# A change to a kernel

A Trainium2 kernel in raw Bass. Each change is traced through the code before it is run; then its result is given, and at the end why.

## The inputs

From the reference program:

~~~python
kernel_name = 'mk_decoder_postln_d4_seqx_r8_6c4b97'
~~~

The reference program's inputs, by name, type and shape:

~~~text
x: float32 [128, 64, 128]
ctx_1024: float32 [128, 64, 128]
itok_Bx1xSx1_0_63: int32 [128, 1, 64, 1]
mask_BxS2_ik0: int32 [128, 64]
L0_attn_wq: float32 [128, 128]
L0_attn_wk: float32 [128, 128]
L0_attn_wv: float32 [128, 128]
L0_attn_wo: float32 [128, 128]
L0_xattn_q_norm_w: float32 [8]
L0_xattn_k_norm_w: float32 [8]
L0_xattn_proj_w: float32 [128, 128]
L0_xattn_proj_b: float32 [128]
L0_ffn_router_weight: float32 [128, 8]
L0_ffn_w1: float32 [8, 128, 352]
L0_ffn_w2: float32 [8, 176, 128]
L1_attn_Wq: float32 [1024, 128]
L1_attn_Wk: float32 [256, 128]
L1_attn_Wv: float32 [256, 128]
L1_attn_Wo: float32 [128, 1024]
L1_xattn_Wq: float32 [128, 128]
L1_xattn_bq: float32 [128]
L1_xattn_Wk: float32 [128, 128]
L1_xattn_bk: float32 [128]
L1_xattn_Wv: float32 [128, 128]
L1_xattn_bv: float32 [128]
L1_xattn_Wo: float32 [128, 128]
L1_xattn_bo: float32 [128]
L1_ffn_in_proj_w: float32 [384, 128]
L1_ffn_in_proj_b: float32 [384]
L1_ffn_out_proj_w: float32 [128, 128]
L1_ffn_out_proj_b: float32 [128]
L1_ffn_ln1_g: float32 [128]
L1_ffn_ln1_b: float32 [128]
L1_ffn_ln2_g: float32 [128]
L1_ffn_ln2_b: float32 [128]
L1_ffn_w_group: float32 [128, 4]
L1_ffn_b_group: float32 [4]
L1_ffn_w_expert: float32 [4, 128, 2]
L1_ffn_b_expert: float32 [4, 2]
L1_ffn_w1: float32 [8, 128, 256]
L1_ffn_b1: float32 [8, 256]
L1_ffn_w2: float32 [8, 256, 128]
L1_ffn_b2: float32 [8, 128]
L2_attn_Wq: float32 [128, 128]
L2_attn_bq: float32 [128]
L2_attn_Wk: float32 [128, 128]
L2_attn_bk: float32 [128]
L2_attn_Wv: float32 [128, 128]
L2_attn_bv: float32 [128]
L2_attn_Wo: float32 [128, 128]
L2_attn_bo: float32 [128]
L2_xattn_Wq: float32 [128, 128]
L2_xattn_bq: float32 [128]
L2_xattn_Wk: float32 [128, 128]
L2_xattn_bk: float32 [128]
L2_xattn_Wv: float32 [128, 128]
L2_xattn_bv: float32 [128]
L2_xattn_Wo: float32 [128, 128]
L2_xattn_bo: float32 [128]
L2_ffn_ln_scale: float32 [128]
L2_ffn_ln_bias: float32 [128]
L2_ffn_attn_w: float32 [128, 128]
L2_ffn_attn_b: float32 [128]
L2_ffn_gate_w: float32 [8, 128]
L2_ffn_w1: float32 [8, 128, 512]
L2_ffn_b1: float32 [8, 512]
L2_ffn_w2: float32 [8, 512, 128]
L2_ffn_b2: float32 [8, 128]
L2_ffn_next_w: float32 [128, 128]
L2_ffn_next_b: float32 [128]
L3_attn_norm1_w: float32 [128]
L3_attn_Wx: float32 [128, 128]
L3_attn_Wy: float32 [128, 128]
L3_attn_conv_w: float32 [4, 128]
L3_attn_conv_b: float32 [128]
L3_attn_Wi: float32 [128, 128]
L3_attn_Wa: float32 [128, 128]
L3_attn_lam: float32 [128]
L3_attn_Wo: float32 [128, 128]
L3_attn_norm2_w: float32 [128]
L3_attn_Wg: float32 [128, 512]
L3_attn_Wu: float32 [128, 512]
L3_attn_Wd: float32 [512, 128]
L3_xattn_ln_q_w: float32 [128]
L3_xattn_ln_q_b: float32 [128]
L3_xattn_w_q: float32 [128, 128]
L3_xattn_b_q: float32 [128]
L3_xattn_ln_k_w: float32 [128]
L3_xattn_ln_k_b: float32 [128]
L3_xattn_w_k: float32 [128, 128]
L3_xattn_b_k: float32 [128]
L3_xattn_ln_v_w: float32 [128]
L3_xattn_ln_v_b: float32 [128]
L3_xattn_w_v: float32 [128, 128]
L3_xattn_b_v: float32 [128]
L3_xattn_ln_o_w: float32 [128]
L3_xattn_ln_o_b: float32 [128]
L3_xattn_w_o: float32 [128, 128]
L3_xattn_b_o: float32 [128]
L3_ffn_W_r: float32 [128, 128]
L3_ffn_W_k: float32 [128, 128]
L3_ffn_W_v: float32 [128, 128]
L3_ffn_mu_r: float32 [128]
L3_ffn_mu_k: float32 [128]
~~~

## The kernel

This version passes the check below. Parts that the changes do not touch are left out, as marked.

~~~python
from contextlib import ExitStack
import numpy as np
import concourse.bass as bass
from concourse import mybir
NB, SEQ, D = 128, 64, 128
HEADS, HD = 16, 8
P = 128
TOK = NB * SEQ
TILES = TOK // P
PAIRS = TILES // 2
BATCH = 512
NBATCH = TOK // BATCH
KVH, GD = 4, 64
HP, HQ = HEADS // 2, HEADS // 4
# ... lines 15 to 22 left out
SQ = ["I", "IQ", "SWAP", "L0q", "L0qs", "L0k", "L0ks", "L0v", "L0o", "L0xo",
# ... lines 24 to 34 left out
        self.sem, self.base = ctx.enter_context(nc.semaphore(name)), 0
# ... lines 36 to 48 left out
def pace(eng, S):
    eng.sem_inc(S["paced"].sem, 1)
# ... lines 51 to 54 left out
    def sb(self, name, shape, dt=F32):
        if name not in self.held:
            self.held[name] = self.enter_context(self.nc.sbuf_tensor(f"{self.layer}_{name}", shape, dt))
        return self.held[name]
# ... lines 59 to 64 left out
        self.mem, self.total, self.drain = mem, total, drain
# ... lines 66 to 68 left out
        self.ok = i is not None or 0 <= c < PAIRS
# ... lines 70 to 79 left out
        self.ok = i is not None or 0 <= c < n
# ... lines 81 to 99 left out
def all_pairs(eng, stages):
    begin, first, ahead = -4, 6, 4
    for n, (slot, drain) in enumerate(stages):
# ... lines 103 to 110 left out
        for c in range(28, PAIRS + drain):
# ... lines 112 to 118 left out
def build(nc, io, out):
    ctx = ExitStack()
    with ctx:
        S = Signals(ctx, nc)
        def sb(name, shape, dt=F32):
            return ctx.enter_context(nc.sbuf_tensor(name, shape, dt))
# ... lines 125 to 127 left out
        W = sb("W", [P, len(SQ), D])
        col = sb("col", [P, len(COL)])
        row = sb("row", [P, len(ROW), D])
# ... lines 131 to 133 left out
        idb = sb("idb", [P, P], BF16)
# ... lines 135 to 137 left out
        maskk = sb("maskk", [P, TILES, SEQ], BF16)
# ... lines 139 to 142 left out
        rowx = sb("rowx", [P, 2, D])
# ... lines 144 to 151 left out
        ident = W[:, SQ.index("I"), :]
# ... lines 153 to 183 left out
        S.advance(dict(zeroed=1))
        def attention(L, q, k, v, o, qs=None, ks=None, bq=None, bqs=None, bk=None, bks=None, bo=None,
                      cq=0, ck=0, cross=False, norm=None, mask=None, ln_o=False, affine=None, keep=None, tally=False, arrive=False, tables=None, follows=None):
            mem = Memory(nc, L) if follows is None else follows.mem
            done_there = {} if follows is None else follows.total
            by_rows = tables is not None
            turned = ks is not None
            turn_c = cross and norm is not None and not by_rows
# ... lines 192 to 202 stand in the diff
            QK = mem.sb("QK", [P, 2, 2, 2 * P])
            KT, QT = QK[:, :, 0, :], QK[:, :, 1, :]
            VS = mem.sb("VS", [P, 2, 4, D]) if by_rows else None
            PR = mem.sb("PR", [P, 2, 4, 2 * HQ, SEQ])
            PT = mem.sb("PT", [P, 2, HP, P])
# ... lines 208 to 210 left out
            OT = mem.sb("OT", [P, 2, 2 * P])
# ... lines 212 to 218 left out
            psS = mem.pb("psS", [P, 4, 2 * HQ, SEQ])
            psP = mem.pb("psP", [P, 2, 4, P])
            psF = mem.pb("psF", [P, 512])
            psB = mem.pb("psB", [P, 512])
            psOT, psJ = psP[:, 0, 0:2, :], psP[:, 1, 0:2, :]
# ... lines 224 to 227 left out
            e = 2 if ln_o else 0
            zero = zeros[:, 0:1]
            GROUPS = ((0, 0, 1), (0, 1, 0), (1, 0, 1), (1, 1, 0))
            def base(name):
                return S[name].base + done_there.get(name, 0)
            def made(eng, name, n):
                if after(n) or done_there.get(name, 0) + n > 0:
# ... lines 235 to 241 stand in the diff
                    return
                eng.wait_ge(S[name].sem, base(name) + (K.h + 1) * each)
            def parity_sem(name, K):
                return S[f"{name}{K.u}"].sem
            def rows_of(K):
                return X[:, bass.ds(K.t, 2), :]
# ... lines 248 to 253 left out
            def count(given, when=True):
                for name, n in given.items():
                    if when:
                        stage.total[name] = stage.total.get(name, 0) + n
            def sync(sp):
                def slot(T):
# ... lines 260 to 263 left out
                    K, N, R_ = T + 2, T + 3, T + 4
                    if (turn_c or tally or by_rows) and R_.ok:
# ... lines 266 to 270 left out
                        sp.dma_start(CS[:, R_.u, :, :], io["ctx"][bass.ds(R_.p * 256, 256), :].rearrange("(t p) d -> p t d", p=P)).then_inc(parity_sem("rows_in", R_), 16)
                    if by_rows and N.ok:
                        made(sp, "o_v", N.p - 1)
                        for a in range(2):
                            pace(sp, S)
                            sp.dma_start(VS[64 * a:64 * a + 64, N.u, :, :], io["ctx"][bass.ds(N.p * 256, 256), :].rearrange("(s k) d -> k s d", s=4)).then_inc(parity_sem("ctx_in", N), 16)
                    if raw and N.ok:
                        made(sp, "f_k", N.p - 1)
                        pace(sp, S)
                        sp.dma_start(CR[:, N.u, :], io["ctxT"][:, bass.ds(N.p * 256, 256)]).then_inc(parity_sem("ctx_in", N), 16)
                    if raw and K.ok:
                        made(sp, "f_v", K.p - 1)
                        pace(sp, S)
                        sp.dma_start(CV[:, K.u, :], io["ctxT"][:, bass.ds(K.p * 256, 256)]).then_inc(parity_sem("side_in", K), 16)
                    if K.ok:
                        made(sp, "k_roped" if turned else "o_k", K.p + 1)
                        pace(sp, S)
                        made(sp, "scores", K.p - 1)
                        for b in range(HQ):
                            sp.dma_start(KB[b:P:HQ, K.u, b, :, :].rearrange("p s k -> p (s k)"), KT[b:P:HQ, K.u, :]).then_inc(parity_sem("keys_in", K), 16)
                    yield
                return slot
            def last(sp):
                if arrive:
                    sp.dma_start(W[:, FIRST_W:, :], io["W"][:, FIRST_W:, :]).then_inc(S["weights_rest"].sem, 16)
                    sp.dma_start(row[:, :, :], io["row"].partition_broadcast(P)).then_inc(S["weights_rest"].sem, 16)
                    sp.dma_start(angles[:, :, :], io["angles"]).then_inc(S["weights_rest"].sem, 16)
                    sp.wait_ge(S["weights_rest"].sem, S["weights_rest"].base + 48)
            def rope_product(eng, n, tab):
                parts = RK[:, n].rearrange("p (c s k) -> p c s k", c=2, s=4)
                return eng.tensor_tensor(parts, parts, rope[:, tab:tab + 2, :].unsqueeze(2).to_broadcast([P, 2, 4, SEQ]), ALU.mult)
            def gpsimd(g):
                def rope_rows(N):
# ... lines 304 to 306 left out
                    parity_wait(g, "rows_in", N, 16)
# ... lines 308 to 337 left out
                def slot(T):
# ... lines 339 to 346 left out
                    if F.ok:
# ... lines 348 to 352 left out
                        if not rows_on_dve:
                            nc.gpsimd.tensor_tensor(RB[:, F.u], RB[:, F.u], mv[:, F.u, :, 0:1].to_broadcast([P, 2, D]), ALU.subtract).then_inc(S["mix"].sem, 1)
# ... lines 355 to 357 left out
                            nc.gpsimd.tensor_tensor(rows_of(F), RB[:, F.u], rs[:, F.u, 1, :].unsqueeze(2).to_broadcast([P, 2, D]), ALU.mult).then_inc(S["out_rows"].sem, 1)
                    A = T - 2
                    if ln_o and A.ok:
                        made(g, "normed", A.p + 1)
                        nc.gpsimd.tensor_tensor(ON[:, A.u], ON[:, A.u], rowx[:, 1, :].unsqueeze(1).to_broadcast([P, 2, D]), ALU.add).then_inc(S["o_sum"].sem, 1)
# ... lines 363 to 367 left out
                    J = T - 2 - e
                    if J.ok and bias_row is not None:
                        made(g, "res", J.p - 1)
                        nc.gpsimd.tensor_tensor(XR[:, J.u], rows_of(J), bias_row.unsqueeze(1).to_broadcast([P, 2, D]), ALU.add).then_inc(S["xres"].sem, 1)
                    if N.ok and by_rows:
                        rope_rows(N)
# ... lines 374 to 380 stand in the diff
                            nc.gpsimd.tensor_tensor(CN[:, N.u], CN[:, N.u], stat2[:, bass.ds(N.t, 2), 1:2].to_broadcast([P, 2, D]), ALU.mult).then_inc(S["ctx_normed"].sem, 1)
                        made(g, "f_tx", N.p - 1)
                        if norm == "ln":
                            nc.gpsimd.tensor_tensor(XS[:, N.u], rows_of(N), stat[:, bass.ds(N.t, 2), 1:2].to_broadcast([P, 2, D]), ALU.mult).then_inc(S["xs"].sem, 1)
                        else:
# ... lines 386 to 391 stand in the diff
                        pace(g, S)
                        nc.gpsimd.tensor_tensor(rows_of(U), rows_of(U), affine[0].unsqueeze(1).to_broadcast([P, 2, D]), ALU.mult).then_inc(S["scaled"].sem, 1)
                        made(g, "scaled", U.p + 1)
                        pace(g, S)
                        nc.gpsimd.tensor_tensor(rows_of(U), rows_of(U), affine[1].unsqueeze(1).to_broadcast([P, 2, D]), ALU.add)
                    if tally and N.ok:
                        parity_wait(g, "rows_in", N, 16)
                        mean_squares(N.p, CS[:, N.u], 0, MC[:, N.u, :], "stat_root", "means")
                    M = T + 2
                    if turned and M.ok:
# ... lines 402 to 405 left out
                        parity_wait(g, "keys_in", M - 2, 16 * HQ)
                        nc.gpsimd.tensor_tensor(KT[:, M.u], RK[:, 0, 0:256], RK[:, 0, 256:512], ALU.add).then_inc(S["k_roped"].sem, 1)
# ... lines 408 to 411 left out
                        nc.gpsimd.tensor_tensor(QT[:, M.u], RK[:, 1, 0:256], RK[:, 1, 256:512], ALU.add).then_inc(S["q_roped"].sem, 1)
                    Y = T - 4
                    if tally and Y.ok:
                        made(g, "out_rows", Y.p + 1)
                        mean_squares(Y.p, rows_of(Y), 1, MS[:, Y.u, :], "stat2_root", "means2")
                    yield
                return slot
            def tensor(pe):
                def scores(T):
                    made(pe, "q_roped" if turned else "o_k" if by_rows else "o_q", T.p + 1)
                    parity_wait(pe, "keys_in", T, 16 * HQ)
                    made(pe, "shifted", T.p)
                    quarter = lambda r: slice(32 * r, 32 * r + 32)
                    pace(pe, S)
                    if mask is per_tile:
# ... lines 427 to 432 stand in the diff
                                for r in range(4):
                                    nc.tensor.matmul(psS[64 * s:64 * s + 64, r], pick[quarter(r), n, :], causal2[quarter(r), n, :].unsqueeze(1).to_broadcast([32, 2 * HQ, SEQ]),
                                                     start=n == 0, stop=False, skip_group_check=True)
                    for j in range(2):
                        for s in range(2):
                            q4 = 2 * j + s
                            for r in range(4):
                                m = nc.tensor.matmul(psS[64 * s:64 * s + 64, r, j * HQ:(j + 1) * HQ, :], QT[quarter(r), T.u, q4 * SEQ:(q4 + 1) * SEQ], KB[quarter(r), T.u, :, q4, :],
                                                     start=mask is None, stop=True, skip_group_check=True)
                    m.then_inc(S["scores"].sem, 1)
                def fill_turn(M):
                    made(pe, "o_v", M.p - 1)
                    if follows is None and M.i is None and M.p == 1:
                        made(pe, "o_q", 1)
# ... lines 447 to 458 stand in the diff
                    made(pe, "ctx_normed", N.p + 1)
                    made(pe, "o_k", N.p)
                    for n, rows in enumerate((CN, XS)):
                        for a in range(2):
                            m = nc.tensor.transpose(psF[:, (2 * n + a) * P:(2 * n + a + 1) * P], rows[:, N.u, a, :], ident)
                    m.then_inc(S["f_k"].sem, 1)
                def fill_projection(N, s_, w, ws, done):
                    m = nc.tensor.matmul(psF[:, 0:256], w, s_[:, N.u, :], start=True, stop=True)
# ... lines 467 to 469 left out
                def fill_v(M):
                    made(pe, "o_q", reached(M, M.p + 2, PAIRS))
                    if raw:
                        parity_wait(pe, "side_in", M, 16)
# ... lines 474 to 478 left out
                    m.then_inc(S["f_v"].sem, 1)
# ... lines 480 to 485 left out
                def slot(T):
                    A, N, H = T - 1, T + 2, T - 2 - e
# ... lines 488 to 507 left out
                    if N.ok and not by_rows:
                        made(pe, "o_tx", N.p + 1)
                        if raw:
                            parity_wait(pe, "ctx_in", N, 16)
# ... lines 512 to 519 left out
                    if N.ok and not by_rows:
                        made(pe, "o_k", N.p + 1)
                        fill_projection(N, XT, q, qs, "f_q")
                    yield
                    if A.ok:
                        made(pe, "pt_a", 4 * A.p + 2)
                        turn_probs(A, 3)
                    yield
                    if H.ok:
                        made(pe, "ot", H.p + 1)
# ... lines 530 to 537 stand in the diff
                        made(pe, "o_v", A.p + 1)
                        made(pe, "normed", A.p)
                        for j in range(2):
                            made(pe, "pt_a", 4 * A.p + 2 * j + 2)
                            for b in range(HP):
                                for s in range(2):
# ... lines 544 to 547 left out
                    M = T + 1
# ... lines 549 to 552 left out
            def scalar(act):
                def copy_probs(A, g_):
                    j, hb, bank = GROUPS[g_]
                    made(act, "turned", 4 * A.p + g_ + 1)
                    nc.scalar.activation(PT[:, j, 4 * hb:4 * hb + 4, :], psP[:, bank], ACT.Copy).then_inc(S["pt_a"].sem, 1)
                def raw_parts(n, biases):
                    if biases[0] is None:
                        return nc.scalar.activation(RK[:, n, :], psF[:, :], ACT.Copy)
                    nc.scalar.activation(RK[:, n, 0:256], psF[:, 0:256], ACT.Identity, bias=biases[0])
                    return nc.scalar.activation(RK[:, n, 256:512], psF[:, 256:512], ACT.Identity, bias=biases[1])
                def slot(T):
                    A, N, H = T - 1, T + 2, T - 2 - e
                    if H.ok:
                        made(act, "o_turned", H.p + 1)
                        made(act, "proj", H.p - 1)
# ... lines 568 to 580 stand in the diff
                        copy_probs(A, 0)
                    yield
                    if N.ok:
                        made(act, "f_k", N.p + 1)
                        if by_rows:
                            made(act, "scores", N.p - 1)
                            parity_wait(act, "keys_in", N - 2, 16 * HQ)
                            nc.scalar.activation(QK[:, N.u].rearrange("p c t -> p (c t)"), psF[:, :], ACT.Copy).then_inc(S["o_k"].sem, 1)
# ... lines 589 to 591 left out
                        else:
                            parity_wait(act, "keys_in", N - 2, 16 * HQ)
                            nc.scalar.activation(KT[:, N.u, :], psF[:, 0:256], ACT.Identity, bias=bk if bk is not None else zero).then_inc(S["o_k"].sem, 1)
# ... lines 595 to 599 left out
                    if N.ok and not by_rows:
# ... lines 601 to 604 left out
                        else:
                            made(act, "scores", N.p - 1)
                            nc.scalar.activation(QT[:, N.u, :], psF[:, 0:256], ACT.Identity, bias=bq if bq is not None else zero).then_inc(S["o_q"].sem, 1)
# ... lines 608 to 615 left out
                    M = T + 1
                    if M.ok:
                        if by_rows:
                            parity_wait(act, "ctx_in", M, 32)
# ... lines 620 to 631 left out
            def vector(dv):
                def slot(T):
                    if T.ok:
# ... lines 635 to 639 left out
                        nc.vector.tensor_tensor(PR[:, T.u].rearrange("p r h k -> p (r h) k"), sc, mx[:, T.u, :].unsqueeze(2).to_broadcast([P, 2 * HEADS, SEQ]), ALU.subtract).then_inc(S["shifted"].sem, 1)
                    yield
                    M = T + 2
# ... lines 643 to 662 left out
                    if J.ok:
# ... lines 664 to 668 left out
                        nc.vector.tensor_tensor(RB[:, J.u], psJ, XR[:, J.u] if bias_row is not None else rows_of(J), ALU.add).then_inc(S["res"].sem, 1)
# ... lines 670 to 697 left out
                    if A.ok:
                        made(dv, "recip", A.p + 1)
                        made(dv, "o_ready" if ln_o else "o_turned", A.p - 1)
                        nc.vector.tensor_tensor(ON[:, A.u].rearrange("p j (b h d) -> p (j b) h d", h=2, d=HD), o3[:, :, 0:2 * HD].rearrange("p x (h d) -> p x h d", h=2),
                                                rden[:, A.u].unsqueeze(3).to_broadcast([P, 2 * HP, 2, HD]), ALU.mult).then_inc(S["normed"].sem, 1)
                    for V_, mean, st, tallied, rooted in ((T + 2, MC, stat2, "means", "stat_root"), (T - 5, MS, stat, "means2", "stat2_root")):
                        if tally and V_.ok:
                            made(dv, tallied, V_.p + 1)
                            pace(dv, S)
                            nc.vector.reciprocal(st[:, bass.ds(V_.t, 2), :].rearrange("p t h -> p (t h)"), mean[:, V_.u, :]).then_inc(S[rooted].sem, 1)
                    yield
                return slot
            count(dict.fromkeys(("xs", "rstd", "var_eps", "out_rows", "f_k", "o_k", "o_v", "scores", "shifted", "maxed", "probs", "normed",
                                 "recip", "ot", "o_turned", "proj", "res", "bn", "stats"), PAIRS))
            count(dict(turned=4 * PAIRS, pt_a=4 * PAIRS, pv=2 * PAIRS, keys_in0=8 * HQ * PAIRS, keys_in1=8 * HQ * PAIRS))
# ... lines 713 to 722 stand in the diff
            count(dict.fromkeys(("o_sum", "o_bn", "o_stats", "o_eps", "o_rstd", "o_ready"), PAIRS), ln_o)
            stage.sync, stage.gpsimd, stage.tensor, stage.scalar, stage.vector, stage.last = sync, gpsimd, tensor, scalar, vector, last
            return stage
        def run(*stages):
            stages[0].leads = len(stages) > 1
# ... lines 728 to 774 left out
        def batches(eng, slot, depth, ahead=0):
            first = 2
# ... lines 777 to 784 left out
        def routed_experts(L, top, weights, router, bias=None, XO=None, later=None):
            gated, NE, GT = top == 2, 8, 16
            HERE = NBATCH - LATER // TB if later is not None else NBATCH
            PARTS = (16, 32, 16) if gated else (32, 16, 16)
# ... lines 789 to 796 left out
            NB_ = [(top * n * P - NE) // BATCH + NE for n in PARTS]
            first = [sum(NB_[:p]) for p in range(len(PARTS) + 1)]
# ... lines 799 to 835 left out
            XT, SG, G = mem.sb("XT", [P, 2, BATCH]), mem.sb("SG", [P, 2, BATCH]) if gated else None, mem.sb("G", [P, 2, 2, BATCH])
# ... lines 837 to 852 left out
            def made(eng, name, n):
                if n > 0:
                    eng.wait_ge(S[name].sem, S[name].base + n)
# ... lines 856 to 862 left out
            with nc.Block() as block:
                @block.sync
                def _(sp):
# ... lines 866 to 888 left out
                    def expert(J):
# ... lines 890 to 892 left out
                        sp.dma_start(WB[:, J % 4, :], io[weights][bass.ds(which, P), :]).then_inc(S[WEIGHTS_IN[J % 4]].sem, 16)
# ... lines 894 to 916 left out
                def _(g):
# ... lines 918 to 932 left out
                    for p in parts:
# ... lines 934 to 939 left out
                        for b in range(lo, hi):
                            made(g, "mix", b - 3)
                            for t in range(b * TB, (b + 1) * TB):
                                for k in range(top):
                                    nc.gpsimd.indirect_dma_start(out=YG[:, b % 4, k, t % TB, :], out_offset=None, in_=sorted_y[p][:, :],
                                                                 in_offset=bass.IndirectOffsetOnAxis(ap=IDY[:, k, t:t + 1], axis=0)).then_inc(S[GATHERED[b % 4]].sem, 16)
# ... lines 946 to 950 left out
                def _(pe):
# ... lines 952 to 990 left out
                    def first_products(J):
# ... lines 992 to 995 left out
                        if gated:
                            made(pe, "silu", 2 * (J - 1) + 1)
                            nc.tensor.matmul(psH[:, 0, :], WB[:, J % 4, 0:P], XT[:, J % 2, :], start=True, stop=True).then_inc(S["hidden"].sem, 1)
                            made(pe, "g_ready", 2 * (J - 1) + 1)
                            nc.tensor.matmul(psH[:, 1, :], WB[:, J % 4, P:2 * P], XT[:, J % 2, :], start=True, stop=True).then_inc(S["hidden2"].sem, 1)
                            made(pe, "g_ready", 2 * J)
                            nc.tensor.matmul(psH[0:112, 2, :], WB[:, J % 4, 2 * P:2 * P + 112], XT[:, J % 2, :], start=True, stop=True).then_inc(S["hidden"].sem, 1)
                        else:
                            for c in range(2):
                                made(pe, "g_ready", 2 * (J - 1) + c + 1)
                                nc.tensor.matmul(psH[:, c, :], WB[:, J % 4, c * P:(c + 1) * P], XT[:, J % 2, :], start=True, stop=True).then_inc(S["hidden"].sem, 1)
# ... lines 1007 to 1022 left out
                def _(act):
                    for b in range(NBATCH):
                        made(act, "turned", b + 1)
                        made(act, "logits", b - 1)
                        nc.scalar.activation(XT[:, b % 2, :], psX[:, b % 2, :], ACT.Copy).then_inc(S["xt_out"].sem, 1)
# ... lines 1028 to 1031 left out
                    def rows(J):
# ... lines 1033 to 1036 left out
                        nc.scalar.activation(XT[:, J % 2, :], psX[:, J % 2, :], ACT.Copy).then_inc(S["xt_out"].sem, 1)
                    def out_and_store(J):
                        if OUT_ON_ACT:
                            made(act, "expert", J + 1)
                            made(act, STORED[J % 3], 16 * (J // 3))
                            nc.scalar.activation(YB[:, J % 3], psO[:, J % 2], ACT.Copy).then_inc(S["expert_out"].sem, 1)
                        made(act, "expert_out", J + 1)
                        nc.scalar.dma_start(rows_at(sorted_y[part_of[J]], (J - first[part_of[J]]) * BATCH), YB[:, J % 3]).then_inc(S[STORED[J % 3]].sem, 16)
# ... lines 1045 to 1083 left out
                def _(dv):
# ... lines 1085 to 1224 left out
                    def side_work(b):
# ... lines 1226 to 1236 left out
                        nc.vector.tensor_copy(stat2[:, tiles, 0:2], cag[:, :, :]).then_inc(S["side_made"].sem, 1)
# ... lines 1238 to 1352 left out
            def made(self, eng, name, n):
                if n > 0:
                    eng.wait_ge(S[name].sem, S[name].base + n)
# ... lines 1356 to 1445 left out
        def deep_micros(eng, slot, ahead=1):
            first, turns = 4, 5
# ... lines 1448 to 1455 left out
        def expert_blocks():
            FC = 4
# ... lines 1458 to 1460 left out
            XS, XN = mem.sb("XS", [P, 2, TB, D]), mem.sb("XN", [P, 2, TB, D])
            XT, XNT, XA = mem.sb("XT", [P, 2, BATCH]), mem.sb("XNT", [P, 2, BATCH]), mem.sb("XA", [P, 2, BATCH])
            H = mem.sb("H", [P, 2, FC, BATCH])
# ... lines 1464 to 1469 left out
            psF, psB = mem.pb("psF", [P, BATCH]), mem.pb("psB", [P, BATCH])
            psH = mem.pb("psH", [P, 2, BATCH])
            def made(eng, name, n):
                if after(n):
                    eng.wait_ge(S[name].sem, S[name].base + n)
            def mask_in(B):
                return S["side_in1"] if B.u else S["side_in0"]
            with nc.Block() as block:
# ... lines 1478 to 1485 left out
                            got = (S["w_in0"] if B.u == 0 else S["w_in1"]).sem
# ... lines 1487 to 1496 left out
                def _(g):
                    def slot(B):
                        N, E = B + 1, B - 2
# ... lines 1500 to 1511 left out
                def _(pe):
                    def slot(B):
                        A, E = B - 1, B - 2
# ... lines 1515 to 1571 left out
                def _(dv):
                    def slot(B):
                        A, E, G_, N = B - 1, B - 2, B - 3, B + 1
# ... lines 1575 to 1620 left out
                            nc.vector.scalar_tensor_tensor(maskk[:, A.rows, :], KEEP[:, :, :], NEG, causal[:, :].unsqueeze(1).to_broadcast([P, TB, SEQ]), ALU.mult, ALU.add).then_inc(S["side_made"].sem, 1)
# ... lines 1622 to 1626 left out
        def channel_mix():
            mem = Memory(nc, "L3f")
            NSEQ = BATCH // SEQ
            XS = mem.sb("XS", [P, 2, TB, D])
# ... lines 1631 to 1639 left out
            def made(eng, name, n):
                if after(n):
                    eng.wait_ge(S[name].sem, S[name].base + n)
# ... lines 1643 to 1653 left out
            with nc.Block() as block:
                @block.gpsimd
                def _(g):
                    def slot(B):
                        A, E, M = B - 1, B - 2, B + 2
                        if M.ok:
                            made(g, "turned", M.b - 1)
                            nc.gpsimd.tensor_copy(XS[:, M.u], X[:, M.rows, :]).then_inc(S["xs"].sem, 1)
# ... lines 1662 to 1697 left out
                def _(act):
                    def slot(B):
                        N = B + 1
                        if N.ok:
# ... lines 1702 to 1704 left out
                            nc.scalar.activation(XP[:, N.u, :, 1:SEQ], seqs(psT[:, N.u, :])[:, :, 0:SEQ - 1], ACT.Copy).then_inc(S["xt_out"].sem, 1)
# ... lines 1706 to 1717 left out
                def _(dv):
                    def slot(B):
                        A, E, G_ = B - 1, B - 2, B - 3
# ... lines 1721 to 1734 left out
        def recurrent_block():
            FC, CK = 4, 4
# ... lines 1737 to 1744 left out
            XN, UN = mem.sb("XN", [P, 2, TB, D]), mem.sb("UN", [P, 2, TB, D])
            XT, UT = mem.sb("XT", [P, 2, BATCH]), mem.sb("UT", [P, 2, BATCH])
# ... lines 1747 to 1762 left out
            def made(eng, name, n):
                if after(n):
                    eng.wait_ge(S[name].sem, S[name].base + n)
# ... lines 1766 to 1817 left out
            with nc.Block() as block:
                @block.gpsimd
                def _(g):
# ... lines 1821 to 1825 left out
                    def slot(B):
                        N, R_, A, E = B + 1, B - 1, B - 2, B - 3
# ... lines 1828 to 1834 left out
                        if N.ok:
# ... lines 1836 to 1842 left out
                            nc.gpsimd.tensor_tensor(XN[:, N.u], X[:, N.rows, :], ms[:, N.u, 0, :].unsqueeze(2).to_broadcast([P, TB, D]), ALU.mult).then_inc(S["xn"].sem, 1)
# ... lines 1844 to 1854 left out
                def _(pe):
# ... lines 1856 to 1861 left out
                    def slot(B):
                        R_, A, E = B - 1, B - 2, B - 3
                        if B.ok:
# ... lines 1865 to 1871 left out
                            nc.tensor.matmul(psX, Wm("L3Wx"), XT[:, B.u, :], start=True, stop=True).then_inc(S["xb"].sem, 1)
# ... lines 1873 to 1891 left out
                        if B.ok:
                            made(pe, "gates_out", B.b)
                            nc.tensor.matmul(psY, Wm("L3Wy"), XT[:, B.u, :], start=True, stop=True).then_inc(S["yb"].sem, 1)
# ... lines 1895 to 1912 left out
                def _(act):
# ... lines 1914 to 1917 left out
                    def slot(B):
                        R_, A = B - 1, B - 2
                        if B.ok:
                            made(act, "turned", B.b + 1)
                            nc.scalar.activation(XT[:, B.u, :], psT[:, :], ACT.Copy, scale=nw[:, 0:1]).then_inc(S["xt_out"].sem, 1)
# ... lines 1923 to 1927 left out
                        if A.ok:
                            made(act, "turned2", A.b + 1)
                            made(act, "hidden", FC * (A.b - 1))
                            nc.scalar.activation(UT[:, A.u, :], psT[:, :], ACT.Copy, scale=nw[:, 1:2]).then_inc(S["u_out"].sem, 1)
# ... lines 1932 to 1950 left out
                def _(dv):
# ... lines 1952 to 1968 left out
                    def slot(B):
                        N, R_, A, E, G_ = B + 1, B - 1, B - 2, B - 3, B - 4
                        if A.ok:
                            made(dv, "h_rstd", A.b + 1)
                            made(dv, "turned2", A.b - 1)
                            nc.vector.tensor_tensor(UN[:, A.u], H1[:, A.u], ms2[:, A.u, 0, :].unsqueeze(2).to_broadcast([P, TB, D]), ALU.mult).then_inc(S["un"].sem, 1)
# ... lines 1975 to 2051 left out
        def grouped_attention(later):
            QC = HEADS // 2
# ... lines 2054 to 2056 left out
            XS, XT = mem.sb("XS", [P, 2, 2, D]), mem.sb("XT", [P, 2, 2 * P])
# ... lines 2058 to 2062 left out
            OT = mem.sb("OT", [P, 2, QC, SEQ])
            RB, st, ag, rs = mem.sb("RB", [P, 2, D]), mem.sb("st", [P, 2, 6]), mem.sb("ag", [P, 2, 2]), mem.sb("rs", [P, 2, 2])
            psF, psS = mem.pb("psF", [P, 2, 512]), mem.pb("psS", [P, 2, 8, SEQ])
            psP, psO = mem.pb("psP", [P, 2, 4, P]), mem.pb("psO", [P, 2, 4, P])
            psJ = psO[:, 0, 0, :]
# ... lines 2068 to 2084 left out
            def copy_out(eng, N, n):
# ... lines 2086 to 2091 left out
                elif kind == "q":
                    if after(2 * N.p - 2):
                        eng.wait_ge(S["scores"].sem, S["scores"].base + 2 * N.p - 2)
                    dst, src = QT[:, N.u, 2 * k:2 * k + 2, :].rearrange("p c t -> p (c t)"), bank
                elif kind == "k":
                    if after(2 * N.p - 2):
                        eng.wait_ge(S["scores"].sem, S["scores"].base + 2 * N.p - 2)
# ... lines 2099 to 2103 left out
                if act:
                    nc.scalar.activation(dst, src, ACT.Copy).then_inc(S["out_a"].sem, 1)
# ... lines 2106 to 2113 left out
            with nc.Block() as block:
                @block.gpsimd
                def _(g):
                    def slot(T):
                        N, A = T + 2, T - 2
                        later.all_rows(g, T)
                        if T.par == 0 and N.ok:
                            if after((N.p - 2) * NFILL + 1):
                                g.wait_ge(S["front"].sem, S["front"].base + (N.p - 2) * NFILL + 1)
                            nc.gpsimd.tensor_copy(XS[:, N.u], X[:, bass.ds(N.t, 2), :]).then_inc(S["xs"].sem, 1)
# ... lines 2124 to 2134 left out
                def _(pe):
# ... lines 2136 to 2159 left out
                    def slot(T):
                        A = T - 1
                        if T.ok:
# ... lines 2163 to 2166 left out
                            for r in range(2):
                                half_ = slice(64 * r, 64 * r + 64)
                                mk = causal[half_, :].unsqueeze(1).to_broadcast([64, QC, SEQ])
# ... lines 2170 to 2178 left out
                            m.then_inc(S["scores"].sem, 1)
# ... lines 2180 to 2214 left out
                def _(act):
                    def slot(T):
                        A = T - 1
                        copies(act, T, 0)
                        if A.ok:
# ... lines 2220 to 2222 left out
                            nc.scalar.activation(PT[:, 0:4, :], psP[:, 0], ACT.Copy).then_inc(S["pt_a"].sem, 1)
                            act.wait_ge(S["turned_b"].sem, S["turned_b"].base + A.t + 1)
                            nc.scalar.activation(PT[:, 4:8, :], psP[:, 1], ACT.Copy).then_inc(S["pt_b"].sem, 1)
# ... lines 2226 to 2229 left out
                        if A.ok:
# ... lines 2231 to 2233 left out
                            nc.scalar.activation(OT[:, 0, :, :], psQ[:, 0], ACT.Copy).then_inc(S["ot_a"].sem, 1)
# ... lines 2235 to 2238 left out
                def _(dv):
                    def slot(T):
                        A, E = T - 1, T - 2
                        later.all_rows(dv, T)
                        if T.ok:
                            sc = psS[:, :, :, :].rearrange("p b h k -> p (b h) k")
                            dv.wait_ge(S["scores"].sem, S["scores"].base + T.t + 1)
# ... lines 2246 to 2249 left out
                            nc.vector.tensor_tensor(PR[:, T.par].rearrange("p (c r) k -> p r c k", r=2), psS[:, :, :, :],
                                                    mx[:, T.par, :].rearrange("p (r c) -> p r c", r=2).unsqueeze(3).to_broadcast([P, 2, QC, SEQ]), ALU.subtract).then_inc(S["shifted"].sem, 1)
                        copies(dv, T, 0)
                        copies(dv, T, 1)
                        if A.ok:
# ... lines 2255 to 2257 left out
                            nc.vector.tensor_copy(OT[:, 1, :, :], psQ[:, 1]).then_inc(S["ot_b"].sem, 1)
                        copies(dv, T, 2)
                        if T.ok:
# ... lines 2261 to 2267 left out
                            nc.vector.tensor_tensor(PR[:, T.par], PR[:, T.par], rden[:, T.par, 1, :].unsqueeze(2).to_broadcast([P, HEADS, SEQ]), ALU.mult).then_inc(S["normed"].sem, 1)
# ... lines 2269 to 2272 left out
                        if A.ok:
# ... lines 2274 to 2276 left out
                            nc.vector.tensor_tensor(RB[:, A.par, :], psJ, X[:, bass.ds(A.t, 1), :].rearrange("p a d -> p (a d)"), ALU.add).then_inc(S["res"].sem, 1)
# ... lines 2278 to 2284 left out
            S.advance(dict.fromkeys(("scores", "maxed", "shifted", "probs", "turned_a", "turned_b", "pt_a", "pt_b", "pv", "normed",
                                     "ot_a", "ot_b", "proj", "res", "bn", "stats", "var_eps", "rstd", "out_rows", "summed", "recip"), TILES))
            S.advance(dict(grouped_in=96))
            S.advance(dict.fromkeys(("own", "mix", "in_bn", "in_stats", "in_eps", "in_rstd", "late_shift", "late_rows"), LATER))
            S.advance({f"gathered{n}": 32 * len(range(n, LATER, 4)) for n in range(4)})
# ... lines 2290 to 2295 stand in the diff
        run(attention("L0x", None, None, None, Wm("L0xo"), bo=R("L0xb"), cross=True, norm="rms", tables=turn_rows))
        rest = Memory(nc, "rest")
        later = LateRows(rest)
        routed_experts("L0f", 2, "w12a", "rwa", later=later)
        grouped_attention(later)
        rest.close()
# ... lines 2302 to 2308 stand in the diff
        keep.close()
        turning = attention("L2a", Wm("L2q"), Wm("L2k"), Wm("L2v"), Wm("L2o"), qs=Wm("L2qs"), ks=Wm("L2ks"), bq=C("L2bq"), bqs=C("L2bqs"),
                  bk=C("L2bk"), bks=C("L2bks"), bo=rowb[:, 2, :], cq=2, ck=2, mask=static)
        run(turning, attention("L2x", Wm("L2xq"), Wm("L2xk"), Wm("L2xv"), Wm("L2xo"), bq=C("L2xbq"), bk=C("L2xbk"), bo=rowb[:, 3, :], cross=True, follows=turning))
        expert_blocks()
        recurrent_block()
# ... lines 2315 to 2348 left out
    T = lambda n: a[n].T
# ... lines 2350 to 2423 left out
~~~

## The check

Each version is built for the chip and then run in the instruction-level simulator with its race detector on. The run must end, and the outputs must be finite and agree with the reference within bounds. A version can fail by a data race, a semaphore race, a deadlock, NaN or inf, wrong values, a read of memory that it has not written, or a refusal by the build. The simulator fills memory that was never written with NaN and refuses most reads of bytes that still belong to an earlier tile.

## Change 1, to the kernel above

~~~diff
--- before.py
+++ after.py
@@ -192,11 +192,13 @@
             raw = cross and not turn_c and not by_rows
             products_on_dve = tally or ln_o
             rows_on_dve = True
+            MQ = mem.sb("MQ", [P, 2, 2, SEQ], BF16) if mask is by_key else None
             XS = mem.sb("XS", [P, 2, 2, D])
             CS, CN = (mem.sb(n, [P, 2, 2, D]) for n in ("CS", "CN")) if turn_c or tally or by_rows else (None, None)
             XR = mem.sb("XR", [P, 2, 2, D])
-            XT = mem.sb("XT", [P, 2, 2 * P])
-            CT = mem.sb("CT", [P, 2, 2 * P]) if turn_c else None
+            CX = mem.sb("CX", [P, 2, 2, 2 * P]) if turn_c else None
+            XT = CX[:, :, 1, :] if turn_c else mem.sb("XT", [P, 2, 2 * P])
+            CT = CX[:, :, 0, :] if turn_c else None
             CR, CV = (mem.sb(n, [P, 2, 2 * P]) for n in ("CR", "CV")) if raw else (None, None)
             RA = mem.sb("RA", [P, 2, 2, 2 * P]) if by_rows else None
             RK = mem.sb("RK", [P, 2, 512]) if turned else None
@@ -235,7 +237,8 @@
                     eng.wait_ge(S[name].sem, base(name) + n)
             src = (CR if raw else CT) if cross else XT
             srcv = (CV if raw else CT) if cross else XT
-            bias_row = rowx[:, 0, :] if ln_o else bo
+            bias_on_pe = by_rows
+            bias_row = rowx[:, 0, :] if ln_o else None if bias_on_pe else bo
             def parity_wait(eng, name, K, each):
                 name = f"{name}{K.u}"
                 if K.i is None and K.c < 0 and name not in done_there:
@@ -374,7 +377,7 @@
                     if N.ok and not by_rows:
                         if turn_c:
                             parity_wait(g, "rows_in", N, 16)
-                            made(g, "f_tc", N.p - 1)
+                            made(g, "f_tx", N.p - 1)
                             pace(g, S)
                             nc.gpsimd.tensor_tensor(CN[:, N.u], CS[:, N.u], stat2[:, bass.ds(N.t, 2), 0:1].to_broadcast([P, 2, D]), ALU.subtract).then_inc(S["ctx_centred"].sem, 1)
                             made(g, "ctx_centred", N.p + 1)
@@ -386,6 +389,11 @@
                             nc.gpsimd.tensor_copy(XS[:, N.u], rows_of(N)).then_inc(S["xs"].sem, 1)
                         if keep is not None:
                             nc.gpsimd.tensor_tensor(keep[0][:, bass.ds(N.t, 2), :], rows_of(N), keep[1].unsqueeze(1).to_broadcast([P, 2, D]), ALU.add)
+                    E = T + 1
+                    if mask is by_key and E.ok:
+                        made(g, "scores", E.p - 1)
+                        pace(g, S)
+                        nc.gpsimd.tensor_copy(MQ[:, E.u], mask(E)).then_inc(S["side_made"].sem, 1)
                     U = T - 4
                     if U.ok and affine is not None:
                         made(g, "out_rows", U.p + 1)
@@ -427,6 +435,15 @@
                         mk = mask(T).unsqueeze(2).to_broadcast([P, 2, HQ, SEQ])
                         for r in range(4):
                             nc.tensor.matmul(psS[:, r].rearrange("p (j b) k -> p j b k", j=2), idb[:, :], mk, start=True, stop=False, skip_group_check=True)
+                    if mask is by_key:
+                        made(pe, "side_made", T.p + 1)
+                        pace(pe, S)
+                        mk = MQ[:, T.u].unsqueeze(2).to_broadcast([P, 2, HQ, SEQ])
+                        for r in range(4):
+                            for s in range(2):
+                                first = 32 * (2 * s + r % 2)
+                                nc.tensor.matmul(psS[64 * s:64 * s + 64, r].rearrange("p (j b) k -> p j b k", j=2), idb[first:first + 32, first:first + 1].to_broadcast([32, SEQ]),
+                                                 mk[first:first + 32], start=True, stop=False, skip_group_check=True)
                     if mask is static:
                         for n in range(2):
                             for s in range(2):
@@ -447,12 +464,11 @@
                     if turn_c:
                         made(pe, "ctx_normed", M.p + 1)
                         for a in range(2):
-                            m = nc.tensor.transpose(psF[:, a * P:a * P + P], CN[:, M.u, a, :], ident)
-                        m.then_inc(S["f_tc"].sem, 1)
-                        made(pe, "o_tc", M.p + 1)
+                            nc.tensor.transpose(psF[:, a * P:a * P + P], CN[:, M.u, a, :], ident)
                     made(pe, "xs", M.p + 1)
+                    side = 2 if turn_c else 0
                     for a in range(2):
-                        m = nc.tensor.transpose(psF[:, a * P:a * P + P], XS[:, M.u, a, :], ident)
+                        m = nc.tensor.transpose(psF[:, (side + a) * P:(side + a + 1) * P], XS[:, M.u, a, :], ident)
                     m.then_inc(S["f_tx"].sem, 1)
                 def fill_rows(N):
                     made(pe, "xs", N.p + 1)
@@ -530,8 +546,10 @@
                         made(pe, "pt_a", reached(T, 4 * T.p - 1, 4 * PAIRS))
                         if not A.ok:
                             made(pe, "res", H.p)
+                        if bias_on_pe:
+                            nc.tensor.matmul(psJ, ident, bo.unsqueeze(1).to_broadcast([P, 2, D]), start=True, stop=False, skip_group_check=True)
                         for a in range(2):
-                            m = nc.tensor.matmul(psJ[:, a, :], OT[:, H.u, a * P:a * P + P], o, start=True, stop=True)
+                            m = nc.tensor.matmul(psJ[:, a, :], OT[:, H.u, a * P:a * P + P], o, start=not bias_on_pe, stop=True, skip_group_check=bias_on_pe)
                         m.then_inc(S["proj"].sem, 1)
                     yield
                     if A.ok:
@@ -568,13 +586,12 @@
                         nc.scalar.activation(OT[:, H.u, :], flat(psOT), ACT.Copy).then_inc(S["ot"].sem, 1)
                     yield
                     if N.ok and not by_rows:
+                        made(act, "f_tx", N.p + 1)
+                        made(act, "f_q" if raw else "f_v", N.p - 1)
                         if turn_c:
-                            made(act, "f_tc", N.p + 1)
-                            made(act, "f_v", N.p - 1)
-                            nc.scalar.activation(CT[:, N.u, :], psF[:, 0:256], ACT.Copy).then_inc(S["o_tc"].sem, 1)
-                        made(act, "f_tx", N.p + 1)
-                        made(act, "f_q" if cross else "f_v", N.p - 1)
-                        nc.scalar.activation(XT[:, N.u, :], psF[:, 0:256], ACT.Copy).then_inc(S["o_tx"].sem, 1)
+                            nc.scalar.activation(CX[:, N.u].rearrange("p c t -> p (c t)"), psF[:, :], ACT.Copy).then_inc(S["o_tx"].sem, 1)
+                        else:
+                            nc.scalar.activation(XT[:, N.u, :], psF[:, 0:256], ACT.Copy).then_inc(S["o_tx"].sem, 1)
                     yield
                     if A.ok:
                         made(act, "pv", 2 * A.p)
@@ -713,10 +730,11 @@
             count(dict.fromkeys(("f_tx", "f_q", "f_v", "o_tx", "o_q"), PAIRS), not by_rows)
             count(dict(rope_parts=4 * PAIRS, rope_sums=2 * PAIRS, ctx_normed=PAIRS, rows_in0=8 * PAIRS, rows_in1=8 * PAIRS, ctx_in0=16 * PAIRS, ctx_in1=16 * PAIRS), by_rows)
             count(dict.fromkeys(("q_roped", "k_roped", "gates_out", "gates"), PAIRS), turned)
+            count(dict(side_made=PAIRS), mask is by_key)
             count(dict(xres=PAIRS), bias_row is not None)
             count(dict(mix=PAIRS), not rows_on_dve)
             count(dict(ctx_in0=8 * PAIRS, ctx_in1=8 * PAIRS, side_in0=8 * PAIRS, side_in1=8 * PAIRS), raw)
-            count(dict(rows_in0=8 * PAIRS, rows_in1=8 * PAIRS, ctx_centred=PAIRS, ctx_normed=PAIRS, f_tc=PAIRS, o_tc=PAIRS), turn_c)
+            count(dict(rows_in0=8 * PAIRS, rows_in1=8 * PAIRS, ctx_centred=PAIRS, ctx_normed=PAIRS), turn_c)
             count(dict(scaled=PAIRS), affine is not None)
             count(dict(rows_rest=16 * MORE, weights_rest=48), arrive)
             count(dict(rows_in0=8 * PAIRS, rows_in1=8 * PAIRS, squares=4 * PAIRS, squares2=4 * PAIRS, means=PAIRS, means2=PAIRS, stat_root=PAIRS, stat2_root=PAIRS), tally)
@@ -2290,6 +2308,7 @@
             S.advance(dict(front=NFILL * PAIRS, out_a=NA * PAIRS, out_d=ND * PAIRS, xs=PAIRS))
             mem.close()
         static = lambda T: causal[:, :]
+        by_key = lambda T: maskk[:, bass.ds(T.t, 2), :]
         per_tile = lambda T: maskk[:, bass.ds(T.t, 2), :]
         run(attention("L0a", Wm("L0q"), Wm("L0k"), Wm("L0v"), Wm("L0o"), qs=Wm("L0qs"), ks=Wm("L0ks"), mask=static, tally=True, arrive=True))
         head_roots()
@@ -2302,7 +2321,7 @@
         keep = Memory(nc, "keep")
         XO = keep.sb("XO", [P, TILES, D])
         masked = attention("L1x", Wm("L1xq"), Wm("L1xk"), Wm("L1xv"), Wm("L1xo"), bq=C("L1bq"), bk=C("L1bk"), bo=rowb[:, 0, :],
-                  cross=True, mask=per_tile)
+                  cross=True, mask=by_key)
         run(masked, attention("L1f", Wm("L1fq"), Wm("L1fk"), Wm("L1fv"), Wm("L1fo"), bq=C("L1fbq"), bk=C("L1fbk"), bo=rowb[:, 1, :],
                   affine=(R("g1"), R("b1")), keep=(XO, R("b2")), follows=masked))
         routed_experts("L1m", 1, "w12b", "rwb", "rbb", XO)
~~~

### Trace

1. The hunks, in order.
 - Allocations: adds `MQ` [P,2,2,64] BF16 for `by_key`; `CT` and `XT` become halves of one `CX` when `turn_c`.
 - `bias_on_pe = by_rows` makes `bias_row` None there.
 - gpsimd: the `CN` guard changes from `f_tc` to `f_tx`.
 - gpsimd: new copy of the mask into `MQ[:, E.u]`, incrementing `side_made`.
 - PE `scores`: eight 32-row mask matmuls into the four `psS` banks.
 - PE `fill_turn`: `CN` goes to psF columns 0:256 and `XS` to 256:512, with only `f_tx`.
 - PE projection: a bias matmul into `psJ` ahead of the two products.
 - ScalarE: one 512-wide copy into `CX` for `turn_c`.
 - Counts: adds `side_made`, drops `f_tc` and `o_tc`.
 - `by_key` is defined, and L1x uses it.

2. Allocation. `MQ` takes 2*2*64*2 = 512 bytes per partition, in L1x only. `CX` takes 2*2*256*4 = 4096 bytes, the same as `XT` plus `CT`. Growth is small. The name `by_key` is a closure variable bound before the first `attention` call, so `mask is by_key` resolves.

3. `MQ` producer and consumer. gpsimd slot T handles E = T+1 under `made(g, "scores", E.p - 1)`; PE reads under `made(pe, "side_made", T.p + 1)`.
 - First trip: T = -1, E.p = 0, no wait, count becomes 1; PE scores(0) waits for 1.
 - E.p = 1 goes to slot 1 of `MQ` with no real wait.
 - E.p = 2 waits for scores >= 1, so pair 0, the last reader of slot 0, is finished.
 - Middle, E.p = 30: waits for 29, so pairs 0..28 are done and slot 0's last reader was 28.
 - Last: E.p = 31 waits for 30; E.p = 32 is not ok. The total is 32, matching `side_made=PAIRS`.
 The `scores` increment rides on the last matmul. The Trainium skill states that matmuls complete in program order, so the earlier mask reads are covered by it.

4. Can the new gpsimd wait close a cycle? In slot T it needs scores of pair T-1. PE scores(T-1) needs `side_made` >= T, given in gpsimd slot T-2. It also needs `shifted` of pair T-2 and `keys_in` of T-1. `xs` for N = T+3 is issued ahead of the new wait in the same slot, and pair T-1 needs only `xs` of an older slot. Each dependency points to an older slot, and no cycle forms.

5. Mask matmul shapes. `first = 32 * (2 * s + r % 2)` gives 0, 32 for s=0 and 64, 96 for s=1. lhsT is `idb[first:first + 32, first:first + 1]` broadcast to [32,64]; rhs is [32,2,4,64], which is 512 columns; the output is 64 partitions by one 2 KiB bank r. Both operands are BF16 and start at the same legal partition. gpsimd touches only SBUF for the copy.

6. What value lands? The broadcast identity column has its one in row `first`, so each output partition receives `MQ[first]`. For s=0, partition 0 or 32 belongs to the tile's first sequence; for s=1, partition 64 or 96 belongs to the second. Does this equal the former full identity product? Only if the mask row is equal for every query of a sequence. The writer of `maskk` before L1x is in lines left out. The printed writer, `KEEP*NEG + causal`, stands in `expert_blocks`, which runs after L1x, so its causal term does not reach this stage. L1x is cross attention, where a padding mask over keys is the natural content. No printed line contradicts the assumption.

7. Accumulation bits. Each mask matmul has start=True over the entire bank and its own two quadrants; s=0 and s=1 touch different quadrants, so neither clears the other. Scores then run with start=False and add. Every column was set first.

8. Row tiles. The skill warns that different row tiles must not write one bank and quadrant at the same time. Bank 3, s=0 has its mask from row group 1 and its score from row group 3. Between them lies the score for r=1, s=0, which uses row group 1 and the same column groups, so it follows that mask's stream; matmuls start in order, so the r=3 score starts later still. Bank 2, s=0 has its mask on group 0, with score r=0 on group 0 between. Banks 0 and 1, s=0 keep one row group. For s=1, bank 2 keeps group 2 and bank 3 group 3, while banks 0 and 1 change group only after the four s=0 scores. The overlap closes through this order.

9. Bias on PE, L0x. `psJ` is `psP[:, 1, 0:2, :]`, 256 columns of one bank. The identity product with `bo` writes the bias on every row and sets the bits; the a=0 and a=1 products use start=False and add on disjoint columns. It is issued after the `ot`, `pt_a` and `res` waits that guarded the old start=True product. `row` was loaded in L0a's `last`, which waits for 48.

10. `bias_row` None. `xres` is neither incremented nor counted. DVE takes `rows_of(J)` directly, and X of that pair is rewritten only after `res`. gpsimd's wait on `res` leaves with its block; it guarded `XR`, now unwritten in this stage. The earlier `xs` read of X reaches `proj` through PE's `xs` wait and the products. The DVE wait for `xres` is among lines left out, but L0a, with `bo` absent, takes the same None branch and has no such increment.

11. `turn_c` path. Both transposes end before `f_tx`, and ScalarE waits for it, then copies 512 columns: first half `CT`, second half `XT`, matching the `CX` indices. `CN`'s reuse waits for `f_tx` N.p-1, covering the transposes two pairs back. `CX` reuse waits for `f_v` N.p-1, the last reader of `CT`; the q product precedes it in pair order. For raw stages the wait remains `f_q`, for self attention `f_v`, as before.

12. Weighing. No certain fault was met. The riskiest access is the single-row read of `MQ` spread over 64 queries: its timing is closed by `made(g, "scores", E.p - 1)` and `made(pe, "side_made", T.p + 1)`, and its value rests on a key-only mask. A pass is the forecast, with wrong values as the leading alternative.

Verdict before the run: it passes the check (chance of passing: 82 in 100).

### Result

The version failed with a data race.

~~~text
PsumBankConflict: PSUM bank conflict (core 0): PE WRITE(L1x_psS) and the earlier PE WRITE(L1x_psS) both use PSUM bank 2, partitions 0-31, and nothing orders them: the earlier instruction is PE instruction #11480 and engine PE is only synchronized with PE instructions through #11467. PSUM collision: two Tensor Engine matmuls from different row tiles (stationary operands at SBUF partitions 0 and 64, tiling mode 32x64) write the same PSUM bank quadrant (partitions 0-63 and 0-63) without ordering. The PE array runs different row tiles of one tiling mode concurrently; on trn2 this is NRT error 1004 (PSUM_COLLISION) at 4 or more fp32 columns per matmul and silently wrong sums at 1-2 columns.
Prior Instruction I-19961 :  PE Matmult out=[dt.float32@L1x_psS_set+1024:[[2048, 64], [1, 512]]] in=[dt.bfloat16@L1x_MQ_set:[[256, 32], [64, 2], [0, 4], [1, 64]], dt.bfloat16@idb_set:[[128, 32], [0, 64]]] start_tensor_calc=True stop_tensor_calc=False tile_size=(32, 64) tile_position=(0, 0) 
Current Instruction I-19967 :  PE Matmult out=[dt.float32@L1x_psS_set+1024:[[2048, 64], [1, 256]]] in=[dt.float32@KB_set+131072:[[2048, 32], [256, 4], [1, 64]], dt.float32@L1x_QK_set+65792:[[1024, 32], [1, 64]]] start_tensor_calc=False stop_tensor_calc=True tile_size=(32, 64) tile_position=(64, 0) 
~~~

## Trying a fix

The message pairs two PE writes to `L1x_psS` bank 2, partitions 0-63. The earlier, #11480, is the mask product for r=2, s=0: `first = 32 * (2 * s + r % 2)` gives 0, row tile 0. The current one is the score product from `quarter(2)`, row tile 64. PE is synchronized only through #11467. Starting in order, with another score between, does not order different row tiles. The `first` line set this off. Bank 3 with s=0 (32 against 96), and banks 0 and 1 with s=1 (64 against 0, 96 against 32), have the same fault. A repair must order all eight mask products before any score. Moving row tiles would need each sequence's mask in the other partition half, so a completion wait is smaller. `static` already uses `quarter(r)` throughout.

~~~diff
--- before.py
+++ after.py
@@ -443,6 +443,8 @@
                             for s in range(2):
                                 first = 32 * (2 * s + r % 2)
-                                nc.tensor.matmul(psS[64 * s:64 * s + 64, r].rearrange("p (j b) k -> p j b k", j=2), idb[first:first + 32, first:first + 1].to_broadcast([32, SEQ]),
-                                                 mk[first:first + 32], start=True, stop=False, skip_group_check=True)
+                                m = nc.tensor.matmul(psS[64 * s:64 * s + 64, r].rearrange("p (j b) k -> p j b k", j=2), idb[first:first + 32, first:first + 1].to_broadcast([32, SEQ]),
+                                                     mk[first:first + 32], start=True, stop=False, skip_group_check=True)
+                        m.then_inc(S["q_roped"].sem, 1)
+                        made(pe, "q_roped", T.p + 1)
                     if mask is static:
                         for n in range(2):
@@ -731,5 +733,5 @@
             count(dict(rope_parts=4 * PAIRS, rope_sums=2 * PAIRS, ctx_normed=PAIRS, rows_in0=8 * PAIRS, rows_in1=8 * PAIRS, ctx_in0=16 * PAIRS, ctx_in1=16 * PAIRS), by_rows)
             count(dict.fromkeys(("q_roped", "k_roped", "gates_out", "gates"), PAIRS), turned)
-            count(dict(side_made=PAIRS), mask is by_key)
+            count(dict(side_made=PAIRS, q_roped=PAIRS), mask is by_key)
             count(dict(xres=PAIRS), bias_row is not None)
             count(dict(mix=PAIRS), not rows_on_dve)
~~~

The last mask product increments `q_roped`; PE waits for T.p + 1 before the scores. Matmuls complete in order, so all eight masks are then finished, in every trip. L1x is not `turned`, so `q_roped` is otherwise idle there, and the count of 32 carries its base to L2a. The new wait depends only on earlier PE work. The remaining risk is a hidden fault: wrong values if mask rows differ among queries, or a left-out use of the semaphore. Chance of passing: 82 in 100.

The patched version passed the check.

The run bears out the cause: with the wait on `q_roped` the conflict is gone, and no other fault showed; the patched version was not run on a chip. The patch cures the fault, for bank 3 at s=0 and banks 0 and 1 at s=1 as well. It orders more than the rule asks: even the r=0 and r=1 scores at s=0, whose row tiles match, now wait for all eight masks. The sentence that a repair must order all eight mask products before any score was too strict, since only the four bank halves whose mask and score row tiles differ need the order. How the count of `q_roped` moves its base for the later stages lies partly in lines left out; the passing run agrees with it.

## Why change 1 failed

The deciding rule is in the message and in the Trainium skill's PSUM page: different row tiles of one tiling mode may not write one bank quadrant at the same time, and software must synchronise them. Queue order does not supply that. The old `per_tile` mask used all 128 rows of `idb[:, :]`, so it was not a 32-row tile of the scores' mode.

The message gives error 1004 on trn2 at 4 or more fp32 columns per matmul, and the two writes here have 512 and 256. Whether they overlap in time on a chip was not tested.

The trace in hindsight. Step 8 looked at the right hazard, named bank 2, s=0 with its mask on group 0 and a score on group 0 between, and then dismissed it: "The overlap closes through this order." It assumed that an intervening score on row group 0 plus in-order starts keeps the later row tile away. The skill's TensorE page says that matmuls of different row tiles run concurrently. In-order completion is offered there for a semaphore on the last tile, which is how the patched version uses it, not as permission to share a bank. The printed formulas `first` and `quarter(r)` showed the mismatch before the run.

The same step waved through bank 3 at s=0 and banks 0 and 1 at s=1.

Step 7's flag argument is sound but does not touch this rule. Step 12's "No certain fault was met" falls with step 8. Step 6's assumption that the mask depends on the key alone agrees with the passing run.

To carry over. When a full-array matmul is split into row tiles, tabulate the row tile, bank and quadrants of every writer of each PSUM bank, mask and scores alike. Writes from two different row tiles of one tiling mode into one bank quadrant need a wait for completion or an explicit drain between them; queue order and a matmul issued in between, as here, do not supply it.
